# A change to a kernel

A Trainium2 kernel in Tile for eight cores. Each change is traced through the code before it is run; then its result is given, and at the end why.

## The kernel

This version passes the check below.

~~~python
from contextlib import ExitStack
import numpy as np
import concourse.bass as bass
import concourse.tile as tile
from concourse import mybir
F32 = mybir.dt.float32
BF16 = mybir.dt.bfloat16
ALU = mybir.AluOpType
ACT = mybir.ActivationFunctionType
EPS = 1e-5
_TRIPLES = [(1, 2, 3), (1, 4, 5), (1, 7, 6), (2, 4, 6), (2, 5, 7), (3, 4, 7), (3, 6, 5)]
def _oct_signs():
    s = np.zeros((8, 8, 8))
    s[0, 0, 0] = 1.0
    for i in range(1, 8):
        s[0, i, i] = 1.0
        s[i, 0, i] = 1.0
        s[i, i, 0] = -1.0
    for a, b, c in _TRIPLES:
        for x, y, z in ((a, b, c), (b, c, a), (c, a, b)):
            s[x, y, z] = 1.0
            s[y, x, z] = -1.0
    return [[int(s[i ^ k, i, k]) for k in range(8)] for i in range(8)]
SIGN = _oct_signs()
SG = ((1, 1), (1, -1), (-1, 1), (-1, -1))
def input_shard_spec():
    return {}
def kernel(tc, ins, outs):
    nc = tc.nc
    P = "L0_attn_"
    ins = {k: v[tuple(slice(None) for _ in v.shape)] for k, v in ins.items()}
    out_d = outs[0][:, :, :].flatten_outer_dims()
    x_d = ins[P + "hidden_states"].flatten_outer_dims()
    w_in = ins[P + "w_in"]
    HV = (slice(0, 256), slice(256, 512))
    with (
        nc.allow_low_precision(reason="bf16 operands, f32 accumulation"),
        nc.allow_non_contiguous_dma(reason="small parameter vectors"),
        tc.sbuf_pool(name="w", bufs=1) as wp,
        tc.sbuf_pool(name="act", bufs=1) as ap,
        tc.psum_pool(name="ps", bufs=8) as pp,
        ExitStack() as ctx,
    ):
        def ps(name, dt=F32):
            return pp.tile([128, 512 if dt == F32 else 1024], dt, name=name, tag="b")
        def mm(out, lhsT, rhs, start, stop, **kw):
            nc.tensor.matmul(out, lhsT=lhsT, rhs=rhs, start=start, stop=stop, **kw)
        def ts(out, in0, s1, op0=ALU.mult, s2=None, op1=None, eng=None):
            kw = {} if op1 is None else {"op1": op1}
            (eng or nc.vector).tensor_scalar(out=out, in0=in0, scalar1=s1, scalar2=s2, op0=op0, **kw)
        def tt(out, in0, in1, op, eng=None):
            (eng or nc.vector).tensor_tensor(out=out, in0=in0, in1=in1, op=op)
        def stt(out, in0, scalar, in1, op0, op1, **kw):
            nc.vector.scalar_tensor_tensor(out=out, in0=in0, scalar=scalar, in1=in1, op0=op0, op1=op1, **kw)
        def act(out, in_, func, **kw):
            nc.scalar.activation(out=out, in_=in_, func=func, **kw)
        ctx.enter_context(tc.manual_schedule(engines={
            mybir.EngineType.PE, mybir.EngineType.Activation, mybir.EngineType.DVE, mybir.EngineType.Pool,
            mybir.EngineType.SP}))
        LNEXP = "natural_log_exp_and_others"
        nc.scalar.preload_act_table_set(LNEXP)
        psp = nc.sync.partition_id()
        pa = nc.scalar.partition_id()
        xs = [ap.tile([128, 512], BF16, name=f"x{s}") for s in range(4)]
        for s, eng, pid in ((3, nc.sync, psp), (1, nc.scalar, pa), (2, nc.sync, psp), (0, nc.scalar, pa)):
            chunk = (pid + (s + 5)) % 8
            eng.dma_start(out=xs[s][:], in_=x_d[bass.ds(chunk * 128, 128), :])
        ones = wp.tile([128, 128], BF16, name="ones")
        nc.vector.memset(ones[:], 1.0)
        heat = wp.tile([128, 512], BF16, name="heat")
        nc.vector.memset(heat[:], 0.0)
        heatp = ps("heatp")
        def warm(n, cols=512):
            for _ in range(n):
                mm(heatp[:, 0:cols], ones[:], heat[:, 0:cols], True, True)
        ident = wp.tile([128, 128], BF16, name="ident")
        nc.gpsimd.affine_select(out=ident[:], in_=ones[:], pattern=[[-1, 128]], compare_op=ALU.is_equal,
                                fill=0.0, base=0, channel_multiplier=1)
        ln1 = wp.tile([128, 4], BF16, name="ln1")
        ln2 = wp.tile([128, 4], BF16, name="ln2")
        cw = wp.tile([128, 6, 4], BF16, name="cw")
        cb = wp.tile([128, 768], BF16, name="cb")
        half1 = wp.tile([128, 128], BF16, name="half1")
        hp = wp.tile([128, 3, 4], BF16, name="hp")
        nc.vector.memset(half1[:], 0.5)
        nc.vector.memset(cb[:], 0.0)
        laterf = wp.tile([128, 128], F32, name="laterf")
        later = wp.tile([128, 128], BF16, name="later")
        tri = wp.tile([128, 128], BF16, name="tri")
        nc.gpsimd.affine_select(out=later[:], in_=ones[:], pattern=[[-1, 128]], compare_op=ALU.is_gt,
                                fill=0.0, base=0, channel_multiplier=1)
        nc.gpsimd.affine_select(out=tri[:], in_=ones[:], pattern=[[1, 128]], compare_op=ALU.is_ge,
                                fill=0.0, base=0, channel_multiplier=-1)
        nc.gpsimd.tensor_copy(out=laterf[:], in_=later[:])
        nc.gpsimd.dma_start(out=ln1[:], in_=ins[P + "ln1_w"].rearrange("(k p) -> p k", p=128))
        nc.gpsimd.dma_start(out=cw[:], in_=ins[P + "conv_w"].rearrange("(g p) j -> p g j", p=128))
        nc.gpsimd.dma_start(out=hp[:, 0, :], in_=ins[P + "dt_bias"].unsqueeze(0).to_broadcast([128, 4]))
        nc.gpsimd.dma_start(out=hp[:, 1, :], in_=ins[P + "A_log"].unsqueeze(0).to_broadcast([128, 4]))
        nc.gpsimd.dma_start(out=cb[0:1, :], in_=ins[P + "conv_b"].unsqueeze(0))
        diag = wp.tile([128, 24, 128], BF16, name="diag")
        cwf = cw[:].rearrange("p g j -> p (g j)")
        ts(cw[:], cw[:], 0.5, eng=nc.gpsimd)
        def diags(lo, hi):
            nc.gpsimd.affine_select(
                out=diag[:, lo:hi, :], in_=cwf[:, lo:hi].unsqueeze(2).to_broadcast([128, hi - lo, 128]),
                pattern=[[0, hi - lo], [-1, 128]], compare_op=ALU.is_equal, fill=0.0, base=0, channel_multiplier=1)
        diags(0, 8)
        nc.gpsimd.dma_start(out=hp[:, 2, :], in_=ins[P + "D"].unsqueeze(0).to_broadcast([128, 4]))
        nc.gpsimd.dma_start(out=ln2[:], in_=ins[P + "ln2_w"].rearrange("(k p) -> p k", p=128))
        wbx = wp.tile([128, 4, 256], BF16, name="wbx")
        wdt = wp.tile([128, 4, 16], BF16, name="wdt")
        wc = wp.tile([128, 4, 512], BF16, name="wc")
        wz = wp.tile([128, 4, 512], BF16, name="wz")
        wo = wp.tile([128, 4, 512], BF16, name="wo")
        nc.sync.dma_start_transpose(out=wdt[:], in_=w_in[1268:1284, :])
        nc.sync.dma_start_transpose(out=wbx[:], in_=w_in[512:768, :])
        nc.sync.dma_start_transpose(out=wc[:], in_=w_in[768:1280, :])
        nc.sync.dma_start_transpose(out=wz[:], in_=w_in[0:512, :])
        og = wp.tile([85, 4, 2, 128], BF16, name="og")
        ou = wp.tile([85, 4, 2, 128], BF16, name="ou")
        od = wp.tile([128, 4, 170], BF16, name="od")
        nc.sync.dma_start_transpose(out=wo[:], in_=ins[P + "w_out"][:, :])
        GR = [(0, 4), (4, 3), (7, 4), (11, 3)]
        wg = [wp.tile([128, 4, 896], BF16, name=f"wg{i}") for i in range(2)]
        wu = [wp.tile([128, 4, 896], BF16, name=f"wu{i}") for i in range(2)]
        wd = [wp.tile([128, 7, 512], BF16, name=f"wd{i}") for i in range(2)]
        for i in range(2):
            nc.sync.dma_start_transpose(out=wg[i][:], in_=ins[P + "gate_w"][i * 896:(i + 1) * 896, :])
            nc.sync.dma_start_transpose(out=wu[i][:], in_=ins[P + "up_w"][i * 896:(i + 1) * 896, :])
        for i in range(2):
            nc.sync.dma_start_transpose(out=wd[i][:], in_=ins[P + "down_w"][:, i * 896:(i + 1) * 896])
        pv = nc.vector.partition_id()
        steps = wp.tile([128, 7], F32, name="steps")
        nc.vector.memset(steps[:, 0:3], 0.0)
        nc.vector.memset(steps[:, 3:7], 1.0)
        mask = wp.tile([128, 4], F32, name="mask")
        nc.vector.tensor_copy(out=mask[:], in_=steps[:, bass.ds(pv % 4, 4)])
        eps1 = wp.tile([128, 1], F32, name="eps1")
        nc.vector.memset(eps1[:], EPS)
        sums = ap.tile([128, 3], F32, name="sums")
        nc.vector.memset(sums[:], 0.0)
        onesf = wp.tile([128, 128], F32, name="onesf")
        nc.vector.memset(onesf[:], 1.0)
        sgn = wp.tile([128, 2], F32, name="sgn")
        nc.vector.memset(sgn[0:64, 0:1], 1.0)
        nc.vector.memset(sgn[64:128, 0:1], -1.0)
        nc.vector.memset(sgn[0:64, 1:2], -1.0)
        nc.vector.memset(sgn[64:128, 1:2], 1.0)
        xpre = ap.tile([128, 515], BF16, name="xpre")
        bpre = ap.tile([128, 515], BF16, name="bpre")
        cpre = ap.tile([128, 4, 131], BF16, name="cpre")
        nc.vector.memset(xpre[:, 0:3], 0.0)
        nc.vector.memset(bpre[:, 0:3], 0.0)
        Am = ap.tile([128, 8, 128], BF16, name="Am")
        Ar = ap.tile([128, 4, 128], BF16, name="Ar")
        hd = [wp.tile([128, 4, 256], BF16, name=f"hd{i}") for i in range(2)]
        nc.vector.memset(Ar[:], 0.0)
        for i in range(2):
            nc.vector.memset(hd[i][:], 0.0)
        ss = ap.tile([128, 4], F32, name="ss")
        r1 = ap.tile([128, 4], F32, name="r1")
        junk = ap.tile([128, 512], F32, name="junk")
        junkv = ap.tile([128, 512], BF16, name="junkv")
        xr = [ap.tile([128, 512], BF16, name=f"xr{s}") for s in range(4)]
        xtp = [ps("xt_ps", BF16) for k in range(4)]
        warm(8)
        def square(s, eng):
            if eng is nc.scalar:
                act(junk[:], xs[s][:], ACT.Square, accum_out=ss[:, s:s + 1])
            else:
                stt(junkv[:], xs[s][:], 1.0, xs[s][:], ALU.mult, ALU.mult, accum_out=ss[:, s:s + 1])
        ln1f = wp.tile([128, 4], F32, name="ln1f")
        xT = ap.tile([128, 4, 512], BF16, name="xT")
        def scale_t(s):
            ts(xr[s][:], xs[s][:], r1[:, s:s + 1], ALU.mult, mask[:, s:s + 1], ALU.mult)
            for k in range(4):
                nc.tensor.transpose(xtp[k][:, s * 128:(s + 1) * 128], xr[s][:, k * 128:(k + 1) * 128], ident[:])
        square(3, nc.scalar)
        square(1, nc.vector)
        act(r1[:, 3:4], ss[:, 3:4], ACT.Ln, scale=1.0 / 512, bias=eps1[:])
        act(r1[:, 3:4], r1[:, 3:4], ACT.Exp, scale=-0.5)
        square(2, nc.scalar)
        scale_t(3)
        warm(5)
        square(0, nc.vector)
        act(r1[:, 0:3], ss[:, 0:3], ACT.Ln, scale=1.0 / 512, bias=eps1[:])
        act(r1[:, 0:3], r1[:, 0:3], ACT.Exp, scale=-0.5)
        nc.vector.tensor_copy(out=ln1f[:], in_=ln1[:])
        for k in range(3):
            ts(xT[:, k, 384:512], xtp[k][:, 384:512], ln1f[:, k:k + 1])
        act(xT[:, 3, 384:512], xtp[3][:, 384:512], ACT.Copy, scale=ln1f[:, 3:4])
        for s in (2, 1, 0):
            scale_t(s)
        for k in range(4):
            if k % 2 == 0:
                ts(xT[:, k, 0:384], xtp[k][:, 0:384], ln1f[:, k:k + 1])
            else:
                act(xT[:, k, 0:384], xtp[k][:, 0:384], ACT.Copy, scale=ln1f[:, k:k + 1])
        negA = wp.tile([128, 4], F32, name="negA")
        act(negA[:], hp[:, 1, :], ACT.Exp)
        dtp = ps("dtp")
        xp, bp = ps("xp"), ps("bp")
        for s in (3, 2, 1, 0):
            for k in range(4):
                mm(dtp[:, s * 4:s * 4 + 4], xT[:, k, s * 128:(s + 1) * 128], wdt[:, k, 12:16], k == 0, k == 3)
        for g, t in ((0, xp), (1, bp)):
            for k in range(4):
                mm(t[:], wbx[:, k, g * 128:(g + 1) * 128], xT[:, k, :], k == 0, k == 3)
        v = ap.tile([128, 4, 4], F32, name="v")
        nv = ap.tile([128, 4, 4], F32, name="nv")
        dt = ap.tile([128, 4, 4], F32, name="dt")
        dtm = ap.tile([128, 4, 4], F32, name="dtm")
        a = ap.tile([128, 4, 4], F32, name="a")
        nA = wp.tile([128, 4, 4], F32, name="nA")
        ab = ap.tile([128, 4], BF16, name="ab")
        alo = ap.tile([128, 4], F32, name="alo")
        stt(nA[:], mask[:].unsqueeze(2).to_broadcast([128, 4, 4]), -1.0, negA[:].unsqueeze(1).to_broadcast([128, 4, 4]),
            ALU.mult, ALU.mult)
        tt(v[:], dtp[:, 0:16].rearrange("p (s h) -> p s h", s=4), hp[:, 0, :].unsqueeze(1).to_broadcast([128, 4, 4]), ALU.add)
        stt(nv[:], v[:], -1.0, v[:], ALU.mult, ALU.min)
        act(nv[:], nv[:], ACT.Exp)
        act(nv[:], nv[:], ACT.Ln, bias=1.0)
        nc.scalar.preload_act_table_set("exp_and_others")
        stt(dt[:], v[:], 0.0, nv[:], ALU.max, ALU.add)
        tt(a[:], dt[:], nA[:], ALU.mult)
        aU = [ap.tile([128, 4, 128], BF16, name=f"aU{i}") for i in range(2)]
        diags(8, 24)
        dI = wp.tile([128, 4, 128], BF16, name="dI")
        nc.gpsimd.affine_select(
            out=dI[:], in_=hp[:, 2, :].unsqueeze(2).to_broadcast([128, 4, 128]),
            pattern=[[0, 4], [-1, 128]], compare_op=ALU.is_equal, fill=0.0, base=0, channel_multiplier=1)
        nc.vector.tensor_copy(out=ab[:], in_=a[:, 3, :])
        tt(alo[:], a[:, 3, :], ab[:], ALU.subtract)
        for i, t in enumerate((ab, alo)):
            nc.gpsimd.affine_select(
                out=aU[i][:], in_=t[:].unsqueeze(2).to_broadcast([128, 4, 128]),
                pattern=[[0, 4], [1, 128]], compare_op=ALU.is_ge, fill=0.0, base=0, channel_multiplier=-1)
        for t, n in ((og, "L0_ffn_w_gate"), (ou, "L0_ffn_w_up")):
            nc.gpsimd.dma_start(out=t[:], in_=ins[n].rearrange("(a b) (p h) d -> p (a b) (h d)", b=2, h=2))
        nc.gpsimd.dma_start(out=od[:], in_=ins["L0_ffn_w_down"].rearrange("(a j) o d -> (j o) a d", j=2))
        nc.vector.tensor_copy(out=xpre[:, 3:515], in_=xp[:])
        nc.scalar.copy(out=bpre[:, 3:515], in_=bp[:])
        tt(dtm[:], dt[:], mask[:].unsqueeze(2).to_broadcast([128, 4, 4]), ALU.mult)
        cps = [ps("c_ps") for hh in range(2)]
        for hh in range(2):
            for h in range(2):
                for k in range(4):
                    hd_ = hh * 2 + h
                    mm(cps[hh][:, h * 131:(h + 1) * 131], wc[:, k, hd_ * 128:(hd_ + 1) * 128], xT[:, k, 381:512], k == 0, k == 3)
        nc.vector.tensor_copy(out=cpre[:, 0:2, :], in_=cps[0][:, 0:262].rearrange("p (h q) -> p h q", h=2))
        nc.scalar.copy(out=cpre[:, 2:4, :], in_=cps[1][:, 0:262].rearrange("p (h q) -> p h q", h=2))
        xt = ap.tile([128, 4, 128], BF16, name="xt")
        bt = ap.tile([128, 3, 128], BF16, name="bt")
        bT = ap.tile([128, 128], BF16, name="bT")
        cT = ap.tile([128, 512], BF16, name="cT")
        xcp = ps("xc_ps")
        for s in range(4):
            o = xcp[:, s * 128:(s + 1) * 128]
            for j in range(4):
                mm(o, xpre[:, s * 128 + j:s * 128 + j + 128], diag[:, j, :], j == 0, False)
            mm(o, half1[:], cb[:, 0:128], False, True)
        wsp = ps("wsp")
        af = a[:].rearrange("p s h -> p (s h)")
        mm(wsp[:, 0:12], laterf[:], af[:, 0:12], True, False)
        mm(wsp[:, 0:8], onesf[:, 0:128], af[:, 4:12], False, False)
        mm(wsp[:, 0:4], onesf[:, 0:128], af[:, 8:12], False, True)
        segp = ps("segp")
        csp = ps("csp")
        aUf = [t[:].rearrange("p h q -> p (h q)") for t in aU]
        mm(segp[:], later[:], aUf[0], True, False)
        mm(segp[:], later[:], aUf[1], False, True)
        mm(csp[:], ones[:], aUf[0], True, False)
        mm(csp[:], ones[:], aUf[1], False, True)
        bcp = ps("bc_ps")
        o = bcp[:, 384:512]
        for j in range(4):
            mm(o, diag[:, 4 + j, :], bpre[:, 384 + j:512 + j], j == 0, False)
        mm(o, cb[:, 128:256], half1[:], False, True)
        for s in range(3):
            o = bcp[:, s * 128:(s + 1) * 128]
            for j in range(4):
                mm(o, bpre[:, s * 128 + j:s * 128 + j + 128], diag[:, 4 + j, :], j == 0, False)
            mm(o, half1[:], cb[:, 128:256], False, True)
        ccp = ps("cc_ps")
        for h in range(4):
            o = ccp[:, h * 128:(h + 1) * 128]
            for j in range(4):
                mm(o, diag[:, 8 + h * 4 + j, :], cpre[:, h, j:j + 128], j == 0, False)
            mm(o, cb[:, 256 + h * 128:384 + h * 128], half1[:], False, True)
        zt = ps("z_ps")
        for h in range(4):
            for k in range(4):
                mm(zt[:, h * 128:(h + 1) * 128], wz[:, k, h * 128:(h + 1) * 128], xT[:, k, 384:512], k == 0, k == 3)
        wt = ap.tile([128, 12], F32, name="wt")
        L = ap.tile([128, 4, 128], BF16, name="L")
        Lf = L[:].rearrange("p h q -> p (h q)")
        E = ap.tile([128, 512], BF16, name="E")
        th = {n: ap.tile([128, 512], F32, name="th" + n) for n in "xbcz"}
        act(th["x"][:], xcp[:], ACT.Tanh)
        stt(xt[:].rearrange("p s c -> p (s c)"), th["x"][:], 1.0, xcp[:], ALU.add, ALU.mult)
        act(wt[:], wsp[:, 0:12], ACT.Exp)
        tt(wt[:], wt[:], dtm[:].rearrange("p s h -> p (s h)")[:, 0:12], ALU.mult)
        xw = ap.tile([128, 3, 4, 128], BF16, name="xw")
        for s in (0, 1):
            tt(xw[:, s], xt[:, s, :].unsqueeze(1).to_broadcast([128, 4, 128]),
               wt[:, s * 4:s * 4 + 4].unsqueeze(2).to_broadcast([128, 4, 128]), ALU.mult, eng=nc.gpsimd)
        act(Lf, segp[:], ACT.Exp)
        act(E[:], csp[:], ACT.Exp)
        for h in range(4):
            ts(xw[:, 2, h, :], xt[:, 2, :], wt[:, 8 + h:9 + h])
        act(th["b"][:], bcp[:], ACT.Tanh)
        junkb = ap.tile([128, 1024], BF16, name="junkb")
        act(junkb[0:85, :], og[:].rearrange("p a b d -> p (a b d)"), ACT.Abs, accum_out=sums[0:85, 0:1])
        act(junkb[:, 0:680], od[:].rearrange("p a d -> p (a d)"), ACT.Abs, accum_out=sums[:, 2:3])
        for h in range(4):
            stt(L[:, h, :], L[:, h, :], dt[:, 3, h:h + 1], tri[:], ALU.mult, ALU.mult)
        stt(bT[:], th["b"][:, 384:512], 1.0, bcp[:, 384:512], ALU.add, ALU.mult)
        stt(bt[:].rearrange("p s c -> p (s c)"), th["b"][:, 0:384], 1.0, bcp[:, 0:384], ALU.add, ALU.mult)
        act(th["c"][:], ccp[:], ACT.Tanh)
        stt(cT[:], th["c"][:], 1.0, ccp[:], ALU.add, ALU.mult)
        cE = ap.tile([128, 512], BF16, name="cE")
        act(th["z"][:], zt[:], ACT.Tanh, scale=0.5)
        gp = ps("gp")
        stp = ps("stp")
        yp = [ps("yp") for _ in range(2)]
        dIf = dI[:].rearrange("p h q -> p (h q)")
        for i in range(2):
            mm(yp[i][:, 0:256], xt[:, 3, :], dIf[:, HV[i]], True, False)
        for n, s in enumerate((2, 0, 1)):
            mm(stp[:], bt[:, s, :], xw[:, s, :, :].rearrange("p h c -> p (h c)"), n == 0, n == 2)
        mm(gp[:], bT[:], cT[:], True, True)
        att = ap.tile([128, 512], BF16, name="att")
        prev = ap.tile([128, 512], BF16, name="prev")
        nc.scalar.copy(out=prev[:], in_=stp[:])
        nc.scalar.preload_act_table_set(LNEXP)
        act(junkb[0:85, :], ou[:].rearrange("p a b d -> p (a b d)"), ACT.Abs, accum_out=sums[0:85, 1:2])
        tt(cE[:], cT[:], E[:], ALU.mult)
        for i in range(2):
            tt(att[:, HV[i]], gp[:, HV[i]], Lf[:, HV[i]], ALU.mult)
        zs = ap.tile([128, 512], F32, name="zs")
        stt(zs[:], th["z"][:], 1.0, zt[:], ALU.add, ALU.mult)
        hps = [ps("hps") for _ in range(2)]
        for i in range(2):
            for h in (2 * i, 2 * i + 1):
                mm(yp[i][:, (h % 2) * 128:(h % 2) * 128 + 128], prev[:, h * 128:(h + 1) * 128], cE[:, h * 128:(h + 1) * 128],
                   False, False)
        for i in range(2):
            mm(hps[i][:, 0:256], ident[:], xs[3][:, HV[i]], True, False)
        yz = ap.tile([128, 512], BF16, name="yz")
        for i in range(2):
            mm(yp[i][:, 0:256], xt[:, 3, :], att[:, HV[i]], False, True)
            stt(yz[:, HV[i]], yp[i][:, 0:256], 0.5, zs[:, HV[i]], ALU.mult, ALU.mult)
        for hf in range(2):
            for i in range(2):
                for h in (2 * hf, 2 * hf + 1):
                    mm(hps[i][:, 0:256], yz[:, h * 128:(h + 1) * 128], wo[:, h, HV[i]], False, h == 3)
        sc = ap.tile([128, 3], F32, name="sc")
        tht = ap.tile([128, 6], F32, name="tht")
        sud = ap.tile([128, 1], F32, name="sud")
        hl = [[wp.tile([85, 1024], BF16, name=f"hl{c}{i}") for i in range(2)] for c in range(2)]
        W1 = {sg: wp.tile([128, 4, 340], BF16, name=f"W1{n}") for n, sg in enumerate(SG)}
        Wm = {sg: wp.tile([128, 8, 64], BF16, name=f"Wm{n}") for n, sg in enumerate((1, -1))}
        Wr = {sg: wp.tile([128, 8, 64], BF16, name=f"Wr{n}") for n, sg in enumerate(SG)}
        nident = wp.tile([128, 128], BF16, name="nident")
        def scales():
            tot = ps("tot")
            mm(tot[:, 0:3], onesf[:, 0:128], sums[:], True, True)
            ts(sc[:], tot[:, 0:3], 1.0 / 87040)
            ts(tht[:, 0:3], sc[:], 0.5)
            ts(tht[:, 3:6], sc[:], -0.5)
            tt(sud[:], sc[:, 1:2], sc[:, 2:3], ALU.mult)
        def tern_up(c):
            w = (og, ou)[c]
            wf = w[:].rearrange("p a b (h d) -> p (a b) h d", h=2)
            for i, op in ((0, ALU.is_gt), (1, ALU.is_lt)):
                ts(hl[c][i][:].rearrange("p (h s d) -> p s h d", h=2, d=64), wf, tht[0:85, c + 3 * i:c + 3 * i + 1], op)
        def tern_down():
            wf = od[:].rearrange("p a (q h) -> p a h q", h=2)
            for i, op in ((0, ALU.is_gt), (1, ALU.is_lt)):
                t = tht[:, 2 + 3 * i:3 + 3 * i]
                ts(hd[i][:, :, 0:85], wf[:, :, 0, :], t, op)
                ts(hd[i][:, :, 85:128], wf[:, :, 1, 0:43], t, op)
                for o in (128, 192):
                    ts(hd[i][:, :, o:o + 42], wf[:, :, 1, 43:85], t, op)
        def oct_up(a_):
            o = ps("ot_ps")
            n = 0
            for c in range(2):
                for half in range(2):
                    for i, e in ((0, ident), (1, nident)):
                        lo = half * 512 + a_ * 128
                        mm(o[:, n * 85:(n + 1) * 85], hl[c][i][:, lo:lo + 128], e[0:85, 0:85], i == 0, i == 1)
                    n += 1
            return o
        def oct_down(blk):
            t = ps("dt_ps")
            for a_ in range(4):
                for i, e in ((0, ident), (1, nident)):
                    mm(t[:, a_ * 128:(a_ + 1) * 128], hd[i][:, a_, blk * 128:(blk + 1) * 128], e[:], i == 0, i == 1)
            return t
        def ev_act(o, i):
            nc.scalar.copy(out=o, in_=i)
        def ev_dve(o, i):
            nc.vector.tensor_copy(out=o, in_=i)
        def flat(t):
            return t[:].rearrange("p j d -> p (j d)")
        ts(nident[:], ident[:], -1.0)
        scales()
        tern_up(0)
        tern_up(1)
        ssa = ap.tile([128, 2], F32, name="ssa")
        r2 = ap.tile([128, 1], F32, name="r2")
        xh = ap.tile([128, 512], F32, name="xh")
        xhh = ap.tile([128, 512], BF16, name="xhh")
        xhl = ap.tile([128, 512], BF16, name="xhl")
        h2 = ap.tile([128, 512], BF16, name="h2")
        ln2f = wp.tile([128, 4], F32, name="ln2f")
        nc.gpsimd.tensor_copy(out=ln2f[:], in_=ln2[:])
        for i in range(2):
            act(junk[:, HV[i]], hps[i][:, 0:256], ACT.Square, accum_out=ssa[:, i:i + 1])
            if i == 0:
                ts(ssa[:, 0:1], ssa[:, 0:1], 1.0 / 512, ALU.mult, EPS, ALU.add)
        act(r2[:], ssa[:, 1:2], ACT.Ln, scale=1.0 / 512, bias=ssa[:, 0:1])
        act(r2[:], r2[:], ACT.Exp, scale=-0.5)
        ts(h2[:, HV[0]], hps[0][:, 0:256], r2[:])
        act(h2[:, HV[1]], hps[1][:, 0:256], ACT.Copy, scale=r2[:])
        h2T = ap.tile([128, 4, 128], BF16, name="h2T")
        h2p = [ps("h2_ps", BF16) for _ in range(2)]
        ots = [oct_up(a_) for a_ in range(3)]
        for k in range(4):
            nc.tensor.transpose(h2p[k // 2][:, (k % 2) * 128:(k % 2) * 128 + 128], h2[:, k * 128:(k + 1) * 128], ident[:])
        for k in (0, 2, 1, 3):
            o = h2p[k // 2][:, (k % 2) * 128:(k % 2) * 128 + 128]
            if k < 2:
                ts(h2T[:, k, :], o, ln2f[:, k:k + 1])
            else:
                act(h2T[:, k, :], o, ACT.Copy, scale=ln2f[:, k:k + 1])
        nc.scalar.preload_act_table_set("silu_and_others")
        for i in range(2):
            tt(xh[:, HV[i]], hps[i][:, 0:256], xs[3][:, HV[i]], ALU.add)
        nc.gpsimd.tensor_copy(out=xhh[:], in_=xh[:])
        tt(xhl[:], xh[:], xhh[:], ALU.subtract, eng=nc.gpsimd)
        for a_ in range(3):
            (ev_dve if a_ % 2 else ev_act)(W1[1, 1][:, a_, :], ots[a_][:, 0:340])
        mp = [ps("mp") for _ in range(2)]
        def mlp_up(i):
            m0, n = GR[i]
            gt, ut = ps("g_ps"), ps("u_ps")
            for w, t in ((wg, gt), (wu, ut)):
                for m in range(n):
                    for k in range(4):
                        q = m0 + m
                        mm(t[:, m * 128:(m + 1) * 128], w[q // 7][:, k, (q % 7) * 128:(q % 7) * 128 + 128], h2T[:, k, :],
                           k == 0, k == 3)
            sg = ap.tile([128, 512], F32, name="sg", bufs=2)
            act(sg[:, 0:n * 128], gt[:, 0:n * 128], ACT.Silu)
            am = ap.tile([128, 512], BF16, name="am", bufs=4)
            tt(am[:, 0:n * 128], ut[:, 0:n * 128], sg[:, 0:n * 128], ALU.mult)
            return am
        def mlp_down(groups, hf):
            for i in groups:
                m0, n = GR[i]
                for m in range(n):
                    q = m0 + m
                    mm(mp[hf][:, 0:256], ams[i][:, m * 128:(m + 1) * 128], wd[q // 7][:, q % 7, HV[hf]], False, q == 13)
        ams = [mlp_up(0)]
        t = oct_up(3)
        ev_dve(W1[1, 1][:, 3, :], t[:, 0:340])
        w1 = {sg: t[:].rearrange("p a c -> p (a c)") for sg, t in W1.items()}
        ts(w1[1, -1], w1[1, 1], sgn[:, 0:1])
        tern_down()
        ams.append(mlp_up(1))
        ts(w1[-1, 1], w1[1, 1], sgn[:, 1:2])
        ts(w1[-1, -1], w1[1, 1], -1.0)
        for hf in range(2):
            mm(mp[hf][:, 0:256], ident[:], xhh[:, HV[hf]], True, False)
            mm(mp[hf][:, 0:256], ident[:], xhl[:, HV[hf]], False, False)
        ams.append(mlp_up(2))
        ams.append(mlp_up(3))
        t = oct_down(0)
        ev_act(flat(Wm[1]), t[:])
        ts(flat(Wm[-1]), flat(Wm[1]), -1.0)
        t = oct_down(1)
        ev_act(flat(Wr[1, 1])[0:64, :], t[0:64, :])
        tv = t[64:128, :].rearrange("p (a b d) -> p a b d", b=2, d=64)
        rv = flat(Wr[1, 1])[64:128, :].rearrange("p (a b d) -> p a b d", b=2, d=64)
        for b in range(2):
            ev_act(rv[:, :, b, :], tv[:, :, 1 - b, :])
        nc.scalar.preload_act_table_set(LNEXP)
        ts(flat(Wr[1, -1]), flat(Wr[1, 1]), sgn[:, 0:1])
        ts(flat(Wr[-1, 1]), flat(Wr[1, 1]), sgn[:, 1:2])
        ts(flat(Wr[-1, -1]), flat(Wr[1, 1]), -1.0)
        mlp_down((0, 1), 0)
        mlp_down((0, 1), 1)
        mlp_down((2, 3), 0)
        mlp_down((2, 3), 1)
        def layernorm(name, halves):
            st = ap.tile([128, 2, 6], F32, name=name + "st")
            for i in range(2):
                nc.vector.bn_stats(out=st[:, i, :], in_=halves(i))
            mv = ap.tile([128, 2], F32, name=name + "mv")
            nc.vector.bn_aggr(out=mv[:], in_=st[:].rearrange("p i s -> p (i s)"))
            rs = ap.tile([128, 1], F32, name=name + "rs")
            act(rs[:], mv[:, 1:2], ACT.Ln, bias=eps1[:])
            act(rs[:], rs[:], ACT.Exp, scale=-0.5)
            return mv, rs
        mv1, rs1 = layernorm("l1", lambda i: mp[i][:, 0:256])
        x2b = ap.tile([128, 512], BF16, name="x2b")
        x2s = ap.tile([128, 512], BF16, name="x2s")
        x2 = ap.tile([128, 512], F32, name="x2")
        x2T = [ap.tile([128, 512], BF16, name=f"x2T{i}") for i in range(2)]
        warm(4)
        nmr = ap.tile([128, 1], F32, name="nmr")
        stt(nmr[:], mv1[:, 0:1], -1.0, rs1[:], ALU.mult, ALU.mult)
        def transpose_x2(src, dst):
            for i in range(2):
                t = ps("x2_ps", BF16)
                for m in (2 * i, 2 * i + 1):
                    nc.tensor.transpose(t[:, (m % 2) * 128:(m % 2) * 128 + 128], src[:, m * 128:(m + 1) * 128], ident[:])
                ev_dve(dst[:, HV[i]], t[:, 0:256])
        ts(x2b[:, HV[0]], mp[0][:, 0:256], mv1[:, 0:1], ALU.subtract, rs1[:], ALU.mult)
        act(x2b[:, HV[1]], mp[1][:, 0:256], ACT.Identity, scale=rs1[:], bias=nmr[:])
        transpose_x2(x2b, x2T[0])
        nc.scalar.preload_act_table_set("silu_and_others")
        nc.gpsimd.tensor_copy(out=x2s[:].rearrange("p (m b d) -> p m b d", b=2, d=64)[:, :, 0, :],
                              in_=x2b[:].rearrange("p (m b d) -> p m b d", b=2, d=64)[:, :, 1, :])
        nc.gpsimd.tensor_copy(out=x2s[:].rearrange("p (m b d) -> p m b d", b=2, d=64)[:, :, 1, :],
                              in_=x2b[:].rearrange("p (m b d) -> p m b d", b=2, d=64)[:, :, 0, :])
        for i in range(2):
            ts(x2[:, HV[i]], mp[i][:, 0:256], mv1[:, 0:1], ALU.subtract, rs1[:], ALU.mult)
        gu = {}
        amT = ap.tile([128, 8, 128], BF16, name="amT")
        arT = ap.tile([128, 4, 128], BF16, name="arT")
        fp = [ps("fp") for _ in range(2)]
        started = [False, False]
        def gate_up(k):
            t = ps("gu_ps")
            for m in range(4):
                i0, i1 = (2 * m, 2 * m + 1) if k % 2 == 0 else (2 * m + 1, 2 * m)
                mm(t[:, 0:340], x2T[k % 2][:, m * 128:(m + 1) * 128], W1[SIGN[i0][k], SIGN[i1][k]][:, (i0 ^ k) // 2, :],
                   m == 0, m == 3)
            sg = ap.tile([128, 170], F32, name="osg", bufs=2)
            act(sg[:], t[:, 0:170], ACT.Silu, scale=sc[:, 0:1])
            tt(Am[:, k, :], t[:, 170:298], sg[:, 0:128], ALU.mult)
            tt(Ar[:, k // 2, (k % 2) * 64:(k % 2) * 64 + 42], t[:, 298:340], sg[:, 128:170], ALU.mult)
        def trans(src, dst, evac):
            t = ps("at_ps", BF16)
            nc.tensor.transpose(t[:, 0:128], src, ident[:])
            evac(dst, t[:, 0:128])
        def down(lhs, w, last=False):
            for hf in range(2):
                for k in range(4 * hf, 4 * hf + 4):
                    mm(fp[hf][:, (k % 4) * 64:(k % 4) * 64 + 64], lhs, w(k), not started[hf], last and k % 4 == 3,
                       skip_group_check=True)
                    started[hf] = True
        def down_main(i):
            down(amT[:, i, :], lambda k: Wm[SIGN[i][k]][:, i ^ k, :])
        def down_rem(m, last=False):
            down(arT[:, m, :], lambda k: Wr[SIGN[2 * m][k], SIGN[2 * m + 1][k]][:, (2 * m) ^ k, :], last)
        def tmain(k, evac=None):
            trans(Am[:, k, :], amT[:, k, :], evac or (ev_dve if k % 2 else ev_act))
        def trem(m, evac=ev_dve):
            trans(Ar[:, m, :], arT[:, m, :], evac)
        gate_up(0)
        gate_up(2)
        transpose_x2(x2s, x2T[1])
        tmain(0)
        gate_up(4)
        down_main(0)
        tmain(2)
        gate_up(6)
        down_main(2)
        tmain(4)
        gate_up(1)
        down_main(4)
        tmain(6)
        gate_up(3)
        down_main(6)
        tmain(1)
        trem(0)
        gate_up(5)
        down_main(1)
        down_rem(0)
        tmain(3)
        trem(1)
        gate_up(7)
        tmain(5, ev_act)
        trem(2, ev_act)
        nc.scalar.preload_act_table_set(LNEXP)
        down_main(3)
        down_rem(1)
        tmain(7, ev_dve)
        trem(3, ev_dve)
        down_main(5)
        down_rem(2)
        down_main(7)
        down_rem(3, last=True)
        t2 = ap.tile([128, 512], F32, name="t2")
        for i in range(2):
            stt(t2[:, HV[i]], fp[i][:, 0:256], sud[:], x2[:, HV[i]], ALU.mult, ALU.add)
        mv2, rs2 = layernorm("l2", lambda i: t2[:, HV[i]])
        mine = ap.tile([128, 512], BF16, name="mine")
        ts(mine[:], t2[:], mv2[:, 0:1], ALU.subtract, rs2[:], ALU.mult)
        every = ap.tile([128, 8, 512], BF16, name="every")
        with tc.collective(replica_groups=[list(range(8))], shared_outs=[every[:]], sems=1) as cc:
            (recv,) = cc.sems
            cc.remote_dma_broadcast_einops(every[:], mine[:], remote_sem=recv, repeat="R p f -> S p R f")
            cc.wait_inc(recv, 16, acquire=[every[:]])
        nc.sync.dma_start(out=out_d.rearrange("(r p) f -> p r f", r=8), in_=every[:])
~~~

## The check

Each version is built for the chip and then run in the instruction-level simulator with its race detector on. The run must end, and the outputs must be finite and agree with the reference within bounds. A version can fail by a data race, a semaphore race, a deadlock, NaN or inf, wrong values, a read of memory that it has not written, or a refusal by the build. The simulator fills memory that was never written with NaN and refuses most reads of bytes that still belong to an earlier tile. Tile gives a tile its slot at its first write; tiles of one tag take their slots in the order in which the code first writes them, while other ready work may be reordered; a deadlock over slots is found when the kernel is built.

## Change 1, to the kernel above

~~~diff
--- before.py
+++ after.py
@@ -3,6 +3,8 @@
 import concourse.bass as bass
 import concourse.tile as tile
 from concourse import mybir
+from concourse.libnrt import ArmIdentity
+from concourse.replica_groups import get_dma_mask_from_physical
 F32 = mybir.dt.float32
 BF16 = mybir.dt.bfloat16
 ALU = mybir.AluOpType
@@ -119,6 +121,9 @@
         og = wp.tile([85, 4, 2, 128], BF16, name="og")
         ou = wp.tile([85, 4, 2, 128], BF16, name="ou")
         od = wp.tile([128, 4, 170], BF16, name="od")
+        for t, n in ((og, "L0_ffn_w_gate"), (ou, "L0_ffn_w_up")):
+            nc.sync.dma_start(out=t[:], in_=ins[n].rearrange("(a b) (p h) d -> p (a b) (h d)", b=2, h=2))
+        nc.sync.dma_start(out=od[:], in_=ins["L0_ffn_w_down"].rearrange("(a j) o d -> (j o) a d", j=2))
         nc.sync.dma_start_transpose(out=wo[:], in_=ins[P + "w_out"][:, :])
         GR = [(0, 4), (4, 3), (7, 4), (11, 3)]
         wg = [wp.tile([128, 4, 896], BF16, name=f"wg{i}") for i in range(2)]
@@ -137,6 +142,7 @@
         nc.vector.tensor_copy(out=mask[:], in_=steps[:, bass.ds(pv % 4, 4)])
         eps1 = wp.tile([128, 1], F32, name="eps1")
         nc.vector.memset(eps1[:], EPS)
+        every = ap.tile([128, 8, 512], BF16, name="every")
         sums = ap.tile([128, 3], F32, name="sums")
         nc.vector.memset(sums[:], 0.0)
         onesf = wp.tile([128, 128], F32, name="onesf")
@@ -235,9 +241,6 @@
             nc.gpsimd.affine_select(
                 out=aU[i][:], in_=t[:].unsqueeze(2).to_broadcast([128, 4, 128]),
                 pattern=[[0, 4], [1, 128]], compare_op=ALU.is_ge, fill=0.0, base=0, channel_multiplier=-1)
-        for t, n in ((og, "L0_ffn_w_gate"), (ou, "L0_ffn_w_up")):
-            nc.gpsimd.dma_start(out=t[:], in_=ins[n].rearrange("(a b) (p h) d -> p (a b) (h d)", b=2, h=2))
-        nc.gpsimd.dma_start(out=od[:], in_=ins["L0_ffn_w_down"].rearrange("(a j) o d -> (j o) a d", j=2))
         nc.vector.tensor_copy(out=xpre[:, 3:515], in_=xp[:])
         nc.scalar.copy(out=bpre[:, 3:515], in_=bp[:])
         tt(dtm[:], dt[:], mask[:].unsqueeze(2).to_broadcast([128, 4, 4]), ALU.mult)
@@ -249,6 +252,60 @@
                     mm(cps[hh][:, h * 131:(h + 1) * 131], wc[:, k, hd_ * 128:(hd_ + 1) * 128], xT[:, k, 381:512], k == 0, k == 3)
         nc.vector.tensor_copy(out=cpre[:, 0:2, :], in_=cps[0][:, 0:262].rearrange("p (h q) -> p h q", h=2))
         nc.scalar.copy(out=cpre[:, 2:4, :], in_=cps[1][:, 0:262].rearrange("p (h q) -> p h q", h=2))
+        sc = ap.tile([128, 3], F32, name="sc")
+        tht = ap.tile([128, 6], F32, name="tht")
+        sud = ap.tile([128, 1], F32, name="sud")
+        isud = ap.tile([128, 1], F32, name="isud")
+        eps2 = ap.tile([128, 1], F32, name="eps2")
+        hl = [[wp.tile([85, 1024], BF16, name=f"hl{c}{i}") for i in range(2)] for c in range(2)]
+        W1 = {sg: wp.tile([128, 4, 340], BF16, name=f"W1{n}") for n, sg in enumerate(SG)}
+        Wm = {sg: wp.tile([128, 8, 64], BF16, name=f"Wm{n}") for n, sg in enumerate((1, -1))}
+        Wr = {sg: wp.tile([128, 8, 64], BF16, name=f"Wr{n}") for n, sg in enumerate(SG)}
+        nident = wp.tile([128, 128], BF16, name="nident")
+        def scales():
+            tot = ps("tot")
+            mm(tot[:, 0:3], onesf[:, 0:128], sums[:], True, True)
+            ts(sc[:], tot[:, 0:3], 1.0 / 87040)
+            ts(tht[:, 0:3], sc[:], 0.5)
+            ts(tht[:, 3:6], sc[:], -0.5)
+            tt(sud[:], sc[:, 1:2], sc[:, 2:3], ALU.mult)
+            nc.vector.reciprocal(out=isud[:], in_=sud[:])
+            stt(eps2[:], isud[:], EPS, isud[:], ALU.mult, ALU.mult)
+        def tern_up(c):
+            w = (og, ou)[c]
+            wf = w[:].rearrange("p a b (h d) -> p (a b) h d", h=2)
+            for i, op in ((0, ALU.is_gt), (1, ALU.is_lt)):
+                ts(hl[c][i][:].rearrange("p (h s d) -> p s h d", h=2, d=64), wf, tht[0:85, c + 3 * i:c + 3 * i + 1], op)
+        def tern_down():
+            wf = od[:].rearrange("p a (q h) -> p a h q", h=2)
+            for i, op in ((0, ALU.is_gt), (1, ALU.is_lt)):
+                t = tht[:, 2 + 3 * i:3 + 3 * i]
+                ts(hd[i][:, :, 0:85], wf[:, :, 0, :], t, op)
+                ts(hd[i][:, :, 85:128], wf[:, :, 1, 0:43], t, op)
+                for o in (128, 192):
+                    ts(hd[i][:, :, o:o + 42], wf[:, :, 1, 43:85], t, op)
+        def oct_up(a_):
+            o = ps("ot_ps")
+            n = 0
+            for c in range(2):
+                for half in range(2):
+                    for i, e in ((0, ident), (1, nident)):
+                        lo = half * 512 + a_ * 128
+                        mm(o[:, n * 85:(n + 1) * 85], hl[c][i][:, lo:lo + 128], e[0:85, 0:85], i == 0, i == 1)
+                    n += 1
+            return o
+        def oct_down(blk):
+            t = ps("dt_ps")
+            for a_ in range(4):
+                for i, e in ((0, ident), (1, nident)):
+                    mm(t[:, a_ * 128:(a_ + 1) * 128], hd[i][:, a_, blk * 128:(blk + 1) * 128], e[:], i == 0, i == 1)
+            return t
+        def ev_act(o, i):
+            nc.scalar.copy(out=o, in_=i)
+        def ev_dve(o, i):
+            nc.vector.tensor_copy(out=o, in_=i)
+        def flat(t):
+            return t[:].rearrange("p j d -> p (j d)")
         xt = ap.tile([128, 4, 128], BF16, name="xt")
         bt = ap.tile([128, 3, 128], BF16, name="bt")
         bT = ap.tile([128, 128], BF16, name="bT")
@@ -296,6 +353,8 @@
         Lf = L[:].rearrange("p h q -> p (h q)")
         E = ap.tile([128, 512], BF16, name="E")
         th = {n: ap.tile([128, 512], F32, name="th" + n) for n in "xbcz"}
+        junkb = ap.tile([128, 1024], BF16, name="junkb")
+        act(junkb[0:85, :], og[:].rearrange("p a b d -> p (a b d)"), ACT.Abs, accum_out=sums[0:85, 0:1])
         act(th["x"][:], xcp[:], ACT.Tanh)
         stt(xt[:].rearrange("p s c -> p (s c)"), th["x"][:], 1.0, xcp[:], ALU.add, ALU.mult)
         act(wt[:], wsp[:, 0:12], ACT.Exp)
@@ -306,16 +365,18 @@
                wt[:, s * 4:s * 4 + 4].unsqueeze(2).to_broadcast([128, 4, 128]), ALU.mult, eng=nc.gpsimd)
         act(Lf, segp[:], ACT.Exp)
         act(E[:], csp[:], ACT.Exp)
+        act(junkb[0:85, :], ou[:].rearrange("p a b d -> p (a b d)"), ACT.Abs, accum_out=sums[0:85, 1:2])
         for h in range(4):
             ts(xw[:, 2, h, :], xt[:, 2, :], wt[:, 8 + h:9 + h])
         act(th["b"][:], bcp[:], ACT.Tanh)
-        junkb = ap.tile([128, 1024], BF16, name="junkb")
-        act(junkb[0:85, :], og[:].rearrange("p a b d -> p (a b d)"), ACT.Abs, accum_out=sums[0:85, 0:1])
         act(junkb[:, 0:680], od[:].rearrange("p a d -> p (a d)"), ACT.Abs, accum_out=sums[:, 2:3])
         for h in range(4):
             stt(L[:, h, :], L[:, h, :], dt[:, 3, h:h + 1], tri[:], ALU.mult, ALU.mult)
         stt(bT[:], th["b"][:, 384:512], 1.0, bcp[:, 384:512], ALU.add, ALU.mult)
         stt(bt[:].rearrange("p s c -> p (s c)"), th["b"][:, 0:384], 1.0, bcp[:, 0:384], ALU.add, ALU.mult)
+        ts(nident[:], ident[:], -1.0)
+        scales()
+        tern_up(0)
         act(th["c"][:], ccp[:], ACT.Tanh)
         stt(cT[:], th["c"][:], 1.0, ccp[:], ALU.add, ALU.mult)
         cE = ap.tile([128, 512], BF16, name="cE")
@@ -333,7 +394,6 @@
         prev = ap.tile([128, 512], BF16, name="prev")
         nc.scalar.copy(out=prev[:], in_=stp[:])
         nc.scalar.preload_act_table_set(LNEXP)
-        act(junkb[0:85, :], ou[:].rearrange("p a b d -> p (a b d)"), ACT.Abs, accum_out=sums[0:85, 1:2])
         tt(cE[:], cT[:], E[:], ALU.mult)
         for i in range(2):
             tt(att[:, HV[i]], gp[:, HV[i]], Lf[:, HV[i]], ALU.mult)
@@ -354,59 +414,6 @@
             for i in range(2):
                 for h in (2 * hf, 2 * hf + 1):
                     mm(hps[i][:, 0:256], yz[:, h * 128:(h + 1) * 128], wo[:, h, HV[i]], False, h == 3)
-        sc = ap.tile([128, 3], F32, name="sc")
-        tht = ap.tile([128, 6], F32, name="tht")
-        sud = ap.tile([128, 1], F32, name="sud")
-        hl = [[wp.tile([85, 1024], BF16, name=f"hl{c}{i}") for i in range(2)] for c in range(2)]
-        W1 = {sg: wp.tile([128, 4, 340], BF16, name=f"W1{n}") for n, sg in enumerate(SG)}
-        Wm = {sg: wp.tile([128, 8, 64], BF16, name=f"Wm{n}") for n, sg in enumerate((1, -1))}
-        Wr = {sg: wp.tile([128, 8, 64], BF16, name=f"Wr{n}") for n, sg in enumerate(SG)}
-        nident = wp.tile([128, 128], BF16, name="nident")
-        def scales():
-            tot = ps("tot")
-            mm(tot[:, 0:3], onesf[:, 0:128], sums[:], True, True)
-            ts(sc[:], tot[:, 0:3], 1.0 / 87040)
-            ts(tht[:, 0:3], sc[:], 0.5)
-            ts(tht[:, 3:6], sc[:], -0.5)
-            tt(sud[:], sc[:, 1:2], sc[:, 2:3], ALU.mult)
-        def tern_up(c):
-            w = (og, ou)[c]
-            wf = w[:].rearrange("p a b (h d) -> p (a b) h d", h=2)
-            for i, op in ((0, ALU.is_gt), (1, ALU.is_lt)):
-                ts(hl[c][i][:].rearrange("p (h s d) -> p s h d", h=2, d=64), wf, tht[0:85, c + 3 * i:c + 3 * i + 1], op)
-        def tern_down():
-            wf = od[:].rearrange("p a (q h) -> p a h q", h=2)
-            for i, op in ((0, ALU.is_gt), (1, ALU.is_lt)):
-                t = tht[:, 2 + 3 * i:3 + 3 * i]
-                ts(hd[i][:, :, 0:85], wf[:, :, 0, :], t, op)
-                ts(hd[i][:, :, 85:128], wf[:, :, 1, 0:43], t, op)
-                for o in (128, 192):
-                    ts(hd[i][:, :, o:o + 42], wf[:, :, 1, 43:85], t, op)
-        def oct_up(a_):
-            o = ps("ot_ps")
-            n = 0
-            for c in range(2):
-                for half in range(2):
-                    for i, e in ((0, ident), (1, nident)):
-                        lo = half * 512 + a_ * 128
-                        mm(o[:, n * 85:(n + 1) * 85], hl[c][i][:, lo:lo + 128], e[0:85, 0:85], i == 0, i == 1)
-                    n += 1
-            return o
-        def oct_down(blk):
-            t = ps("dt_ps")
-            for a_ in range(4):
-                for i, e in ((0, ident), (1, nident)):
-                    mm(t[:, a_ * 128:(a_ + 1) * 128], hd[i][:, a_, blk * 128:(blk + 1) * 128], e[:], i == 0, i == 1)
-            return t
-        def ev_act(o, i):
-            nc.scalar.copy(out=o, in_=i)
-        def ev_dve(o, i):
-            nc.vector.tensor_copy(out=o, in_=i)
-        def flat(t):
-            return t[:].rearrange("p j d -> p (j d)")
-        ts(nident[:], ident[:], -1.0)
-        scales()
-        tern_up(0)
         tern_up(1)
         ssa = ap.tile([128, 2], F32, name="ssa")
         r2 = ap.tile([128, 1], F32, name="r2")
@@ -494,24 +501,25 @@
         mlp_down((0, 1), 1)
         mlp_down((2, 3), 0)
         mlp_down((2, 3), 1)
-        def layernorm(name, halves):
+        def layernorm(name, halves, eps):
             st = ap.tile([128, 2, 6], F32, name=name + "st")
             for i in range(2):
                 nc.vector.bn_stats(out=st[:, i, :], in_=halves(i))
             mv = ap.tile([128, 2], F32, name=name + "mv")
             nc.vector.bn_aggr(out=mv[:], in_=st[:].rearrange("p i s -> p (i s)"))
             rs = ap.tile([128, 1], F32, name=name + "rs")
-            act(rs[:], mv[:, 1:2], ACT.Ln, bias=eps1[:])
+            act(rs[:], mv[:, 1:2], ACT.Ln, bias=eps[:])
             act(rs[:], rs[:], ACT.Exp, scale=-0.5)
-            return mv, rs
-        mv1, rs1 = layernorm("l1", lambda i: mp[i][:, 0:256])
+            nmr = ap.tile([128, 1], F32, name=name + "nm")
+            stt(nmr[:], mv[:, 0:1], -1.0, rs[:], ALU.mult, ALU.mult)
+            return mv, rs, nmr
+        mv1, rs1, nmr1 = layernorm("l1", lambda i: mp[i][:, 0:256], eps1)
         x2b = ap.tile([128, 512], BF16, name="x2b")
         x2s = ap.tile([128, 512], BF16, name="x2s")
         x2 = ap.tile([128, 512], F32, name="x2")
+        xq = ap.tile([128, 512], BF16, name="xq")
         x2T = [ap.tile([128, 512], BF16, name=f"x2T{i}") for i in range(2)]
         warm(4)
-        nmr = ap.tile([128, 1], F32, name="nmr")
-        stt(nmr[:], mv1[:, 0:1], -1.0, rs1[:], ALU.mult, ALU.mult)
         def transpose_x2(src, dst):
             for i in range(2):
                 t = ps("x2_ps", BF16)
@@ -519,7 +527,7 @@
                     nc.tensor.transpose(t[:, (m % 2) * 128:(m % 2) * 128 + 128], src[:, m * 128:(m + 1) * 128], ident[:])
                 ev_dve(dst[:, HV[i]], t[:, 0:256])
         ts(x2b[:, HV[0]], mp[0][:, 0:256], mv1[:, 0:1], ALU.subtract, rs1[:], ALU.mult)
-        act(x2b[:, HV[1]], mp[1][:, 0:256], ACT.Identity, scale=rs1[:], bias=nmr[:])
+        act(x2b[:, HV[1]], mp[1][:, 0:256], ACT.Identity, scale=rs1[:], bias=nmr1[:])
         transpose_x2(x2b, x2T[0])
         nc.scalar.preload_act_table_set("silu_and_others")
         nc.gpsimd.tensor_copy(out=x2s[:].rearrange("p (m b d) -> p m b d", b=2, d=64)[:, :, 0, :],
@@ -528,6 +536,7 @@
                               in_=x2b[:].rearrange("p (m b d) -> p m b d", b=2, d=64)[:, :, 0, :])
         for i in range(2):
             ts(x2[:, HV[i]], mp[i][:, 0:256], mv1[:, 0:1], ALU.subtract, rs1[:], ALU.mult)
+        ts(xq[:], x2[:], isud[:])
         gu = {}
         amT = ap.tile([128, 8, 128], BF16, name="amT")
         arT = ap.tile([128, 4, 128], BF16, name="arT")
@@ -553,6 +562,9 @@
                     mm(fp[hf][:, (k % 4) * 64:(k % 4) * 64 + 64], lhs, w(k), not started[hf], last and k % 4 == 3,
                        skip_group_check=True)
                     started[hf] = True
+        def residual():
+            for hf in range(2):
+                mm(fp[hf][:, 0:256], ident[:], xq[:, HV[hf]], False, False, skip_group_check=True)
         def down_main(i):
             down(amT[:, i, :], lambda k: Wm[SIGN[i][k]][:, i ^ k, :])
         def down_rem(m, last=False):
@@ -573,6 +585,7 @@
         tmain(4)
         gate_up(1)
         down_main(4)
+        residual()
         tmain(6)
         gate_up(3)
         down_main(6)
@@ -595,15 +608,25 @@
         down_rem(2)
         down_main(7)
         down_rem(3, last=True)
-        t2 = ap.tile([128, 512], F32, name="t2")
-        for i in range(2):
-            stt(t2[:, HV[i]], fp[i][:, 0:256], sud[:], x2[:, HV[i]], ALU.mult, ALU.add)
-        mv2, rs2 = layernorm("l2", lambda i: t2[:, HV[i]])
         mine = ap.tile([128, 512], BF16, name="mine")
-        ts(mine[:], t2[:], mv2[:, 0:1], ALU.subtract, rs2[:], ALU.mult)
-        every = ap.tile([128, 8, 512], BF16, name="every")
+        mv2, rs2, nmr2 = layernorm("l2", lambda i: fp[i][:, 0:256], eps2)
+        ts(mine[:, HV[0]], fp[0][:, 0:256], mv2[:, 0:1], ALU.subtract, rs2[:], ALU.mult)
+        act(mine[:, HV[1]], fp[1][:, 0:256], ACT.Identity, scale=rs2[:], bias=nmr2[:])
+        cores = {c.logical: c for c in (ArmIdentity(k, n=128) for k in range(128))}
+        total = 0
         with tc.collective(replica_groups=[list(range(8))], shared_outs=[every[:]], sems=1) as cc:
             (recv,) = cc.sems
-            cc.remote_dma_broadcast_einops(every[:], mine[:], remote_sem=recv, repeat="R p f -> S p R f")
-            cc.wait_inc(recv, 16, acquire=[every[:]])
-        nc.sync.dma_start(out=out_d.rearrange("(r p) f -> p r f", r=8), in_=every[:])
+            for arm in tc.SwitchCoreId([mybir.EngineType.Pool], n=128):
+                rank = arm.logical % 8
+                base = arm.logical - rank
+                root = cores[base].pa
+                masks = [get_dma_mask_from_physical(cores[base + q].pa.phys, root.phys) for q in range(8)]
+                if rank:
+                    cc.remote_dma(every[:, rank, :], mine[:], remote_sem=recv, pid=root.pnc, routing_id=root.rid,
+                                  dma_engine_mask=masks[rank])
+                else:
+                    cc.wait_entry_barrier(synchronizes=[])
+                    cc.wait_inc(recv, sum(m.bit_count() for m in masks[1:]), acquire=[every[:]])
+        od_ = out_d.rearrange("(r p) f -> p r f", r=8)
+        nc.sync.dma_start(out=od_[:, 0, :], in_=mine[:])
+        nc.sync.dma_start(out=od_[:, 1:8, :], in_=every[:, 1:8, :])
~~~

### Trace

1. Hunks in order.
- Imports: `ArmIdentity`, `get_dma_mask_from_physical`.
- Loads of `og`, `ou`, `od` move from the Pool queue to SP, ahead of the `wo` transpose.
- `every` is created earlier, with no write added.
- Ternary tiles and helpers move up; `isud` and `eps2` are new.
- The `Abs` sums of `og` and `ou` run earlier on ScalarE.
- `nident`, `scales()` and `tern_up(0)` move up, and with them the tag "b" tile `tot`.
- `layernorm` takes `eps` and returns a negated mean times `rs`.
- `xq` is new; `residual()` adds matmuls into `fp`.
- `t2` goes; the second norm reads `fp`.
- The broadcast becomes a gather to rank 0; the output store splits in two.

2. Moved loads. `nc.sync.dma_start(out=t[:], in_=ins[n].rearrange(...))` fills `og` and `ou`, and a separate `nc.sync.dma_start` fills `od`. The Trainium skill states that a casting DMA belongs to GpSimd only. Is the source bf16? The dtypes are not printed. `x_d` and `w_in` already reach BF16 tiles through SP or ACT, which suggests bf16 throughout but does not prove it for the ffn names. This stays a small risk. Shapes are unchanged: 85 partitions by 1024 elements, and 128 by 680. Descriptor counts are far below 65,535 per engine.

3. Early sums. `sums` is zeroed by a memset near the start. Column 0 comes from `og`, column 1 from `ou`, column 2 from `od`. Rows 85..127 of columns 0 and 1 keep the memset zero. `mm(tot[:, 0:3], onesf..., sums[:])` comes after all three `Abs` lines in the code, and `junkb` is now created before the first of them. `sc`, `tht`, `hl` and `nident` are all created before use. `tern_down()` still follows `tht`. All these dependencies point backward.

4. PSUM slots for tag "b", eight of them. `heatp` holds one until `warm(4)`.
- The four `xtp`, `dtp`, `xp` and `bp` make eight.
- `cps` (2), `xcp` and `wsp` follow the `xtp` releases; `segp`, `csp` and `bcp` follow `dtp`, `xp` and `bp`.
- `ccp` and `zt` follow the `cps` evacuations.
- `tot` comes next. `xcp` ends at the `xt` line, `wsp` at the `wt` exp, `segp` and `csp` at their exps; all precede `scales()` in the code and none waits for `tot`.
- After it, `yp`, `yp`, `stp`, `gp` make the set `heatp, ccp, zt, tot, yp, yp, stp, gp`: exactly eight, with `bcp` already evacuated by the `bT` and `bt` lines.
- `hps` can take the slots of `tot` and `ccp`, whose last readers (`ts(sc...)` and the `cT` line) come earlier on VectorE.
- Then `heatp`, two `hps`, three `ots` and two `h2p` make eight, as before.
No slot cycle appears.

5. PE order: the `tot` matmul sits after the `zt` matmuls and waits for the `od` sum on ScalarE. That sum waits for tanh of `bcp`, whose matmuls precede it. VectorE reaches `ts(sc...)` after the `bt` line. ScalarE work before the `od` sum needs only earlier matmuls. No cross wait closes a loop.

6. Scale algebra. Before: `t2 = fp * sud + x2`. After: `fp + x2 * isud`, which is `t2 / sud`. Its variance is divided by `sud` squared, and `stt(eps2[:], isud[:], EPS, isud[:], ALU.mult, ALU.mult)` gives EPS divided by `sud` squared. The normalised result is identical in exact arithmetic. `xq` is bf16, so the residual picks up a relative rounding of about 2^-9, comparable to the bf16 output. `sud` is a product of two mean absolute weights, nonzero for ordinary weights.

7. `residual()` and the hidden bits. `down_main(0)` issues k=0 on `fp[0]` with start True, which clears the bank's bits; k=1,2,3 on disjoint 64-column slices overwrite and set theirs. `fp[1]` is the same for k=4..7. By `residual()`, after `down_main(4)`, columns 0..255 of both banks have their bits set. A start-False matmul over 0..255 therefore adds, as the Trainium skill's PSUM page states. `xq` is written by VectorE before `gate_up(0)`. `down_rem(3, last=True)` still comes last. The sum is complete.

8. Second norm. `bn_stats` reads both `fp` banks on VectorE. Then VectorE reads `fp[0]` and ScalarE reads `fp[1]`, which are separate banks. `nmr2` is `-mean * rs`, so Identity gives `(x - mean) * rs`. `mine` is written fully: columns 0..255 by VectorE, 256..511 by ScalarE. `Ln` and `Exp` run under the LNEXP set preloaded earlier.

9. Gather on rank 0. Ranks 1..7 each send `mine` into `every[:, rank, :]` with mask `masks[rank]`. Rank 0 waits for `sum(m.bit_count() for m in masks[1:])`, seven masks for seven senders. If each engine in a mask adds one, the count is exact and a partial arrival cannot satisfy it. `acquire=[every[:]]` precedes the store. Chunk 0 on rank 0 comes from `mine` directly. Does `synchronizes=[]` leave a sender free before the root is ready? Root's `every` has no earlier user, and the sends come from inside the collective; the builder's barrier for them is not printed.

10. The same tail on rank 3. The arm has `if rank:` and issues one `remote_dma` whose destination is `root.pnc`. No `wait_inc` runs, and no core names rank 3 as a destination. Who writes rank 3's own `every`? The tile line was moved without a memset, and no other line writes it locally. The old broadcast, which filled every core's copy, is gone.

11. The last line stands outside the arms: `nc.sync.dma_start(out=od_[:, 1:8, :], in_=every[:, 1:8, :])`. On ranks 1..7 it reads 7 × 512 bf16 per partition that nothing wrote there. `shared_outs` may satisfy Tile's dependency tracking, but no bytes arrive. The simulator holds NaN in them. The first store puts rank 3's own `mine` into chunk 0 of its output, also not the reference's chunk 0. Does any line keep these stores to rank 0? None does. The one escape is a check that looks only at rank 0's output and tolerates the copying of unwritten bytes elsewhere; the printed text does not say so.

12. Weighing. The compute changes close, including the riskiest of them, `residual()`, through `started` and the full cover of columns 0..255. The SP load dtype is a minor doubt. The certain event on every schedule is the read of unwritten `every[:, 1:8, :]` on seven of eight cores, met at the final store; NaN in those outputs follows from it. The forecast is a read of unwritten memory, with a substantial chance of a pass if only rank 0 is judged.

Verdict before the run: it reads memory that it has not written, or goes out of bounds (chance of passing: 46 in 100).

### Result

The version read memory that it had not written, or went out of bounds.

~~~text
concourse.bass_interp.WorkerFailure: Worker process crashed during simulation: 4 (exit code 1)
Worker 4 raised RuntimeError: Attempt to read data for sbuf tensor every_186 (id: 40) accessed memory that's uninitialized
~~~

## Why change 1 failed

Another version passed the same check. Against the failing version:

~~~diff
--- before.py
+++ after.py
@@ -613,10 +613,10 @@
         ts(mine[:, HV[0]], fp[0][:, 0:256], mv2[:, 0:1], ALU.subtract, rs2[:], ALU.mult)
         act(mine[:, HV[1]], fp[1][:, 0:256], ACT.Identity, scale=rs2[:], bias=nmr2[:])
         cores = {c.logical: c for c in (ArmIdentity(k, n=128) for k in range(128))}
-        total = 0
+        od_ = out_d.rearrange("(r p) f -> p r f", r=8)
         with tc.collective(replica_groups=[list(range(8))], shared_outs=[every[:]], sems=1) as cc:
             (recv,) = cc.sems
-            for arm in tc.SwitchCoreId([mybir.EngineType.Pool], n=128):
+            for arm in tc.SwitchCoreId([mybir.EngineType.Pool, mybir.EngineType.SP], n=128):
                 rank = arm.logical % 8
                 base = arm.logical - rank
                 root = cores[base].pa
@@ -627,6 +627,5 @@
                 else:
                     cc.wait_entry_barrier(synchronizes=[])
                     cc.wait_inc(recv, sum(m.bit_count() for m in masks[1:]), acquire=[every[:]])
-        od_ = out_d.rearrange("(r p) f -> p r f", r=8)
-        nc.sync.dma_start(out=od_[:, 0, :], in_=mine[:])
-        nc.sync.dma_start(out=od_[:, 1:8, :], in_=every[:, 1:8, :])
+                    nc.sync.dma_start(out=od_[:, 0, :], in_=mine[:])
+                    nc.sync.dma_start(out=od_[:, 1:8, :], in_=every[:, 1:8, :])
~~~

After the collective, the failing version runs `nc.sync.dma_start(out=od_[:, 1:8, :], in_=every[:, 1:8, :])` on every core. The collective is now a gather. Under `if rank:`, ranks 1 to 7 each push `mine` into slice `rank` of `every` at `root.pnc`. No core pushes to a non-root core, and no local line writes its `every`.

A wait does not help. A reader after the join waits for the largest count over the arms, and the join pads the other arms up to it. On worker 4 that orders the store but brings no data, so SP reads seven unwritten slices. The message names worker 4 and `every_186`.

In the original, a similar store stood outside any arm. It was protected by `remote_dma_broadcast_einops`, which filled all eight slices on every core.

The repair adds `mybir.EngineType.SP` to `SwitchCoreId` and moves both stores into the root's `else` arm, behind its `wait_inc` with `acquire=[every[:]]`. The bad read is gone, so this is a cure.

The rule that decides the case is the check's refusal to read unwritten memory. Nothing printed describes such a check on the chip; there, ranks 1 to 7 would presumably copy whatever bytes their SBUF held to `out_d` (inferred, not run). Whether that harms a result depends on how the cores' outputs are laid out and judged, which is not printed.

The trace in hindsight. The forecast was right. Steps 10 and 11 decided it: `every` loses the broadcast's writes on non-root cores, and no line keeps the stores to rank 0. Seven slices of 512 is correct, as is the eight-slot count of step 4.

Step 12 is false where it says "NaN in those outputs follows from it": worker 4 raised at the read itself, so no output was judged.

Step 11's escape, a check that "tolerates the copying of unwritten bytes elsewhere", is settled: it does not.

Step 9 rested on a guess ("If each engine in a mask adds one") and left the entry barrier open. The near version keeps both as they were and passes. That pass also clears step 2's dtype doubt for the build and the simulator.

To carry over. When a broadcast is replaced by a gather to one core, check every later read of the landing buffer that stands outside the core arms: on the other cores a wait may be satisfied while no bytes arrive, so the read belongs in the receiving core's arm, with its engine in the switch.
